# A change to a kernel

A Trainium2 kernel in raw Bass. Each change is traced through the code before it is run; then its result is given, and at the end why.

## The inputs

From the reference program:

~~~python
kernel_name = 'mk_dlrm_tower_d1_rec_r8_039e06'
~~~

The reference program's inputs, by name, type and shape:

~~~text
dense_ctx: float32 [512, 16]
ids: int32 [512, 32]
tbl_0: float32 [125000, 64]
tbl_1: float32 [1000, 64]
tbl_2: float32 [1250, 64]
tbl_3: float32 [125000, 64]
tbl_4: float32 [12500, 64]
tbl_5: float32 [1000, 64]
tbl_6: float32 [1000, 64]
tbl_7: float32 [1250, 64]
tbl_8: float32 [12500, 64]
tbl_9: float32 [1250, 64]
tbl_10: float32 [1250, 64]
tbl_11: float32 [125000, 64]
tbl_12: float32 [1250, 64]
tbl_13: float32 [1250, 64]
tbl_14: float32 [1000, 64]
tbl_15: float32 [1250, 64]
tbl_16: float32 [12500, 64]
tbl_17: float32 [1000, 64]
tbl_18: float32 [1000, 64]
tbl_19: float32 [1250, 64]
tbl_20: float32 [1000, 64]
tbl_21: float32 [12500, 64]
tbl_22: float32 [1250, 64]
tbl_23: float32 [12500, 64]
tbl_24: float32 [12500, 64]
tbl_25: float32 [1250, 64]
tbl_26: float32 [1250, 64]
tbl_27: float32 [1000, 64]
tbl_28: float32 [12500, 64]
tbl_29: float32 [1250, 64]
tbl_30: float32 [1250, 64]
tbl_31: float32 [1000, 64]
W_top1: float32 [272, 512]
b_top1: float32 [512]
W_top2: float32 [512, 256]
b_top2: float32 [256]
W_top3: float32 [256, 1]
L0_rec_W0: float32 [128, 1024]
L0_rec_b0: float32 [128]
L0_rec_W1: float32 [128, 4096]
L0_rec_b1: float32 [128]
~~~

## The kernel

This version passes the check below.

~~~python
from contextlib import ExitStack
import numpy as np
import concourse.bass as bass
from concourse import mybir
B, F, DE, H = 512, 32, 64, 128
P = 128
NC = B // P
HF = F // 2
NS = HF // 2
NX = HF * HF
NBK = 2 * NS
BW = HF + 4
NP = NBK * BW
NQ = 4
CW = NP // NQ
TB = HF + 1
NT = NBK // NQ * TB
NN = NT + 1
BP = P // 2
KB = 4
NK = BP // KB
NJ = NK // 2
KP = 2 * KB
XW = HF + NS
PPS = 2
F1, F2 = 512, 256
DC = 16
NG = 8
NDT = (NN + 3) // 4
NE = 9
VORDER = [*[("near", m) for m in range(HF)], *[("cross", m) for m in range(HF, F)],
          *[("near", m) for m in range(HF, F)], *[("cross", m) for m in range(HF)]]
XPAIR = {0: 0, 2: 1, 4: 2, 6: 3}
TURN = ((8, 4), (20, 5), (23, 6), (26, 7))
def coefficient_groups(j):
    return range(NE + 2 * j, min(NE + 2 * j + 2, NDT))
def bank_uses():
    uses = [("x", 0, g) for g in range(NG - 1)] + [("d", 0, n) for n in range(NE)] + [("x", 0, NG - 1)]
    for c in range(NC):
        for j in range(NJ):
            if c == 0:
                uses += [("d", 0, n) for n in coefficient_groups(j)]
            else:
                uses += [(layer, c - 1, 0) for layer, at in (("h1", 1), ("h2", 4), ("y", 7)) if at == j]
            if c < NC - 1 and j in XPAIR:
                uses.append(("x", c + 1, XPAIR[j]))
        if c < NC - 1:
            uses += [("x", c + 1, g) for _, g in TURN]
    return uses
def build(nc, ids, tables, near_a, near_b, cross_a, cross_b, w1t, w0z, b0, b1, ctxt, wt1, bt1, wt2, bt2, wt3, out):
    f32, i32 = mybir.dt.float32, mybir.dt.int32
    ALU, ACT = mybir.AluOpType, mybir.ActivationFunctionType
    with ExitStack() as ctx:
        def sb(name, shape, dt=f32):
            return ctx.enter_context(nc.sbuf_tensor(name, shape, dt))
        def sem(name):
            return ctx.enter_context(nc.semaphore(name))
        xt_n, u_n = BP * 2 * XW, CW * P
        U_AT = 2 * xt_n
        D_AT = U_AT + u_n
        MAIN_N = U_AT + 2 * u_n
        main = sb("main", [P, MAIN_N])
        XT = main[:, 0:U_AT].rearrange("p (c b m) -> p c b m", c=2, m=2 * XW)
        U = main[:, U_AT:MAIN_N].rearrange("p (c n h b) -> p c n h b", c=2, h=2, b=BP)
        W1T = main[:, U_AT:U_AT + F * H].rearrange("p (m o) -> p m o", m=F)
        near_at = U_AT + F * H
        NEAR, NEAR_B = [main[:, near_at + i * NQ * NN:near_at + (i + 1) * NQ * NN].rearrange("p (q n) -> p q n", q=NQ)
                        for i in range(2)]
        cross_at = near_at + 2 * NQ * NN
        CROSS, CROSS_B = [main[:, cross_at + i * NX:cross_at + (i + 1) * NX] for i in range(2)]
        assert cross_at + 2 * NX <= D_AT and NN <= CW
        D = main[:, D_AT:D_AT + NN * P].rearrange("p (n q m) -> p n q m", q=NQ, m=F)
        coef = sb("coef", [P, NN * H])
        DT = coef[:, :].rearrange("p (n o) -> p n o", o=H)
        FX = coef[:, 0:F * NX].rearrange("p (m n) -> p m n", m=F)
        def in_main(at, dims):
            return bass.AP(main[:, 0:1].tensor, at, [[MAIN_N, P]] + dims)
        def in_fx(at, dims):
            return bass.AP(coef[:, 0:1].tensor, at, [[NN * H, P]] + dims)
        PP = sb("PP", [P, PPS, KP, NP])
        W0Z = sb("W0Z", [P, 8, H])
        ZT = sb("ZT", [P, 2, P])
        XG = sb("XG", [P, F + 1, DE])
        WT1, WT1C, WT2 = sb("WT1", [P, 2, F1]), sb("WT1C", [DC, F1]), sb("WT2", [P, 4, F2])
        H1, H2, Y = sb("H1", [P, 4, P]), sb("H2", [P, 2, P]), sb("Y", [1, B])
        CTX = sb("CTX", [DC, B])
        ident = sb("ident", [P, P])
        idx = sb("idx", [P, NC, F], i32)
        b0s, b1s = sb("b0s", [P, 1]), sb("b1s", [P, 1])
        b64 = sb("b64", [P, 2])
        bt1s, bt2s, wt3s = sb("bt1s", [P, 4]), sb("bt2s", [P, 2]), sb("wt3s", [P, 2])
        psum = ctx.enter_context(nc.psum_tensor("psum", [P, 8, 512], f32))
        bank = [psum[:, i, :] for i in range(8)]
        ids_in, cross_in, near_in, small_in = sem("ids_in"), sem("cross_in"), sem("near_in"), sem("small_in")
        w1_in = [sem(f"w1_in{i}") for i in range(4)]
        w0z_in, mlp_in = sem("w0z_in"), sem("mlp_in")
        id_zero, id_done = sem("id_zero"), sem("id_done")
        gathered = [sem(f"gathered{i}") for i in range(NQ)]
        zeroed = sem("zeroed")
        cross_sum, near_sum, b_sum = sem("cross_sum"), sem("near_sum"), sem("b_sum")
        v_mm, v_ev = sem("v_mm"), sem("v_ev")
        moved = sem("moved")
        dt_mm = sem("dt_mm")
        pair_act, pair_dve = sem("pair_act"), sem("pair_dve")
        x_mm = sem("x_mm")
        xt_full, wrapped = sem("xt_full"), sem("wrapped")
        pp_ready, e_ready = sem("pp_ready"), sem("e_ready")
        t_mm, u_ev = sem("t_mm"), sem("u_ev")
        z_mm, z_ev = sem("z_mm"), sem("z_ev")
        h1_mm, h1_ev, h2_mm, h2_ev = sem("h1_mm"), sem("h1_ev"), sem("h2_mm"), sem("h2_ev")
        y_mm, y_ev, out_done = sem("y_mm"), sem("y_ev"), sem("out_done")
        pair_uses = bank_uses()
        pair_bank, pair_out, counts = {}, {}, {pair_act: 0, pair_dve: 0}
        for i, use in enumerate(pair_uses):
            by = pair_dve if use[0] == "d" and use[2] % 2 and use[2] < NE else pair_act
            counts[by] += 1
            pair_bank[use] = 4 + i % 2
            pair_out[use] = by, counts[by]
        pair_before = dict(zip(pair_uses[2:], pair_uses))
        def coefficient_slot(n):
            return coef[:, 4 * n * H:min(4 * n + 4, NN) * H]
        block = ctx.enter_context(nc.Block())
        @block.sync
        def _(sp):
            sp.dma_start(idx[:, :, :], ids).then_inc(ids_in, 16)
            for i in range(4):
                sp.dma_start(W1T[:, 8 * i:8 * i + 8, :], w1t[:, 8 * i:8 * i + 8, :]).then_inc(w1_in[i], 16)
                if i == 1:
                    sp.dma_start(CROSS, cross_a).then_inc(cross_in, 16)
                    sp.dma_start(CROSS_B, cross_b).then_inc(cross_in, 16)
            sp.dma_start(W0Z[:, :, :], w0z).then_inc(w0z_in, 16)
            sp.dma_start(WT1[:, :, :], wt1[0:2 * P, :].rearrange("(k p) n -> p k n", p=P)).then_inc(mlp_in, 16)
            sp.dma_start(WT1C[:, :], wt1[2 * P:, :]).then_inc(mlp_in, 16)
            sp.dma_start(WT2[:, :, :], wt2.rearrange("(k p) n -> p k n", p=P)).then_inc(mlp_in, 16)
            sp.wait_ge(y_ev, 1)
            sp.dma_start(out.rearrange("b o -> o b"), Y[:, :]).then_inc(out_done, 16)
            sp.wait_ge(out_done, 16)
        @block.gpsimd
        def _(pool):
            pool.memset(ident[:, :], 0.0).then_inc(id_zero, 1)
            pool.wait_ge(id_zero, 1)
            pool.affine_select(out=ident[:, :], in_=ident[:, :], compare_op=ALU.not_equal, fill=1.0, base=0,
                               pattern=[[-1, P]], channel_multiplier=1).then_inc(id_done, 1)
            pool.wait_ge(ids_in, 16)
            for c in range(NC):
                if c:
                    pool.wait_ge(wrapped, c)
                for f in range(F):
                    if c and f % 8 == 0:
                        pool.wait_ge(gathered[f // 8], 128 * c)
                    if c and f % 4 == 0:
                        pool.wait_ge(x_mm, NG * (c - 1) + f // 4 + 1)
                    pool.indirect_dma_start(
                        out=XG[:, f, :], out_offset=None, in_=tables[f],
                        in_offset=bass.IndirectOffsetOnAxis(ap=idx[:, c, f:f + 1], axis=0),
                    ).then_inc(gathered[f // 8], 16)
        @block.vector
        def _(dve):
            v = nc.vector
            ends = PP[:, :, :, :].rearrange("p s b (n w) -> p (s b) n w", w=BW)
            v.memset(ends[:, :, 0:1, BW - 1], 1.0).then_inc(zeroed, 1)
            v.memset(ends[:, :, 1:NBK, BW - 1], 0.0).then_inc(zeroed, 1)
            v.memset(NEAR[:, 1:NQ, NT:NN], 0.0).then_inc(zeroed, 1)
            dve.wait_ge(near_in, 48)
            for q, n in ((0, HF), (1, 0)):
                v.tensor_tensor(NEAR[:, q::2, n:NT], NEAR[:, q::2, n:NT], NEAR_B[:, q::2, n:NT], ALU.add).then_inc(near_sum, 1)
            dve.wait_ge(cross_in, 32)
            v.tensor_tensor(CROSS, CROSS, CROSS_B, ALU.add).then_inc(cross_sum, 1)
            dve.wait_ge(small_in, 96)
            v.tensor_scalar_mul(b64[:, 0:1], b0s[:, :], float(DE)).then_inc(b_sum, 1)
            v.tensor_scalar_mul(b64[:, 1:2], b1s[:, :], float(DE)).then_inc(b_sum, 1)
            def move(half, second):
                m0, base = (0, HF * NX) if half else (HF, 0)
                turn = 1 if half else -1
                for s in range(1 if second else 0, NS + 1):
                    if s == NS:
                        parts = (0, 4), (4, NS)
                    else:
                        cut = HF - s if half else s
                        parts = (0, cut), (cut, HF)
                    for j0, j1 in parts:
                        if j1 == j0:
                            continue
                        if s == NS:
                            q, n, step = 2 * half + j0 // 4, HF, TB
                        else:
                            q, n, step = 2 * half + s // 4, s % 4 * TB + j0, 1
                        d = in_main(D_AT + n * P + q * F + m0, [[step * P, j1 - j0], [1, HF]])
                        other = (j0 + turn * s) % HF
                        off = base + (other * NX + j0 * HF if second else j0 * NX + other * HF)
                        last = v.tensor_tensor(d, d, in_fx(off, [[NX + HF, j1 - j0], [1, HF]]), ALU.add)
                        if (s, j1) == (NS, NS):
                            last.then_inc(moved, 1)
                        yield
            def moves(half):
                yield from move(half, False)
                dve.wait_ge(moved, 3 - 2 * half)
                yield from move(half, True)
            def wrap_field(c):
                dve.wait_ge(gathered[0], 128 * (c + 1))
                v.tensor_copy(XG[:, F, :], XG[:, 0, :]).then_inc(wrapped, 1)
            def coefficients_out(n):
                if pair_out["d", 0, n][0] is pair_dve:
                    dve.wait_ge(dt_mm, n + 1)
                    slot = coefficient_slot(n)
                    v.tensor_copy(slot, bank[pair_bank["d", 0, n]][:, 0:slot.shape[1]]).then_inc(pair_dve, 1)
            dve.wait_ge(v_ev, F)
            for _ in moves(1):
                pass
            wrap_field(0)
            dve.wait_ge(v_ev, 2 * F)
            for _ in moves(0):
                pass
            for n in range(NE):
                coefficients_out(n)
            def repeat(c):
                dve.wait_ge(*pair_out["x", c, NG - 1])
                at = (c % 2) * xt_n
                v.tensor_copy(in_main(at, [[2 * XW, BP], [NS + F, 2], [1, NS]]),
                              in_main(at + HF, [[2 * XW, BP], [NS, 2], [1, NS]])).then_inc(xt_full, 1)
                dve.wait_ge(xt_full, c + 1)
            def products(c, j):
                n = NJ * c + j
                if n >= PPS:
                    dve.wait_ge(t_mm, 2 * (n - PPS + 1))
                pp = PP[:, n % PPS].rearrange("p b (s w) -> p b s w", w=BW)
                x0 = (c % 2) * xt_n + KP * j * 2 * XW + NS
                for g in range(2):
                    at = x0 + g * HF
                    v.tensor_tensor(pp[:, :, g * NS:(g + 1) * NS, 0:HF],
                                    in_main(at, [[2 * XW, KP], [0, NS], [1, HF]]),
                                    in_main(at, [[2 * XW, KP], [2 * g - 1, NS], [1, HF]]), ALU.mult)
                x = XT[:, c % 2, KP * j:KP * j + KP, NS:NS + F].rearrange("p b (g m) -> p b g m", g=2)
                v.tensor_tensor(pp[:, :, :, HF].rearrange("p b (g m) -> p b g m", g=2),
                                x[:, :, :, 0:NS], x[:, :, :, NS:HF], ALU.mult).then_inc(pp_ready, 1)
            for c in range(NC):
                repeat(c)
                for j in range(NJ):
                    products(c, j)
                    if j == NJ - 3 and c < NC - 1:
                        wrap_field(c + 1)
            for k in (1, 3):
                dve.wait_ge(h1_mm, 4 * (NC - 1) + k + 1)
                v.tensor_scalar(H1[:, k, :], bank[k][:, 0:P], bt1s[:, k:k + 1], 0.0, ALU.add, ALU.max).then_inc(h1_ev, 1)
            dve.wait_ge(h2_mm, 2 * NC)
            v.tensor_scalar(H2[:, 1, :], bank[5][:, 0:P], bt2s[:, 1:2], 0.0, ALU.add, ALU.max).then_inc(h2_ev, 1)
        @block.scalar
        def _(act):
            a = nc.scalar
            def copy(dst, src):
                return a.activation(dst, src, ACT.Copy)
            for dst, src in ((NEAR[:, :, 0:NT], near_a), (NEAR_B[:, :, 0:NT], near_b), (NEAR[:, 0, NT:NN], b0)):
                act.dma_start(dst, src).then_inc(near_in, 16)
            for dst, src in ((b0s[:, :], b0), (b1s[:, :], b1), (bt1s[:, :], bt1), (bt2s[:, :], bt2),
                             (wt3s[:, :], wt3), (CTX[:, :], ctxt)):
                act.dma_start(dst, src).then_inc(small_in, 16)
            for n, (what, m) in enumerate(VORDER):
                act.wait_ge(v_mm, n + 1)
                src = bank[n % 4]
                if what == "near":
                    copy(D[:, :, :, m].rearrange("p n q -> p q n"),
                         src[:, 0:NQ * NN].rearrange("p (q n) -> p q n", q=NQ)).then_inc(v_ev, 1)
                elif m < HF:
                    copy(FX[:, m, :], src[:, 0:NX]).then_inc(v_ev, 1)
                else:
                    copy(FX[:, m, :].rearrange("p (j a) -> p a j", a=HF),
                         src[:, 0:NX].rearrange("p (a j) -> p a j", a=HF)).then_inc(v_ev, 1)
            def dt_out(n):
                if pair_out["d", 0, n][0] is pair_act:
                    act.wait_ge(dt_mm, n + 1)
                    slot = coefficient_slot(n)
                    copy(slot, bank[pair_bank["d", 0, n]][:, 0:slot.shape[1]]).then_inc(pair_act, 1)
            def x_out(c, g):
                act.wait_ge(x_mm, NG * c + g + 1)
                src = bank[pair_bank["x", c, g]].rearrange("p (m b) -> p b m", m=4)
                xt = XT[:, c % 2]
                at = NS + 4 * g
                copy(xt[0:64, :, at:at + 4], src[0:64, 0:BP, :])
                n = 4 if g < NG - 1 else 3
                last = copy(xt[64:128, :, at + 1:at + 1 + n], src[64:128, BP:P, 0:n])
                if n == 3:
                    last = copy(xt[64:128, :, NS:NS + 1], src[64:128, BP:P, 3:4])
                last.then_inc(pair_act, 1)
            def e_columns(n):
                c, j = divmod(n, NJ)
                act.wait_ge(*pair_out["x", c, NG - 1])
                if n >= PPS:
                    act.wait_ge(t_mm, 2 * (n - PPS + 1))
                copy(PP[:, n % PPS].rearrange("p b (s w) -> p b s w", w=BW)[:, :, :, HF + 1:HF + 3],
                     XT[:, c % 2, KP * j:KP * j + KP, NS:NS + F].rearrange("p b (s w) -> p b s w", w=2)).then_inc(e_ready, 1)
            for g in range(NG - 1):
                x_out(0, g)
            for n in range(NE):
                dt_out(n)
            x_out(0, NG - 1)
            e_columns(0)
            e_columns(1)
            act.wait_ge(b_sum, 2)
            def moments_out(c, k):
                n = NK * c + k
                act.wait_ge(t_mm, n + 1)
                if c == 1 and k == 0:
                    act.wait_ge(dt_mm, NDT)
                if c >= 2 and k == 0:
                    act.wait_ge(z_mm, c - 1)
                copy(U[:, c % 2, :, :, KB * k:KB * k + KB].rearrange("p n h i -> p h n i"),
                     psum[:, 2 * (n % 2):2 * (n % 2) + 2, 0:KB * CW].rearrange("p h (i n) -> p h n i", i=KB)).then_inc(u_ev, 1)
            def z_out(c):
                act.wait_ge(z_mm, c + 1)
                a.activation(ZT[:, 1, :], bank[6][:, 0:P], ACT.Identity, bias=b64[:, 1:2]).then_inc(z_ev, 1)
                a.activation(ZT[:, 0, :], bank[7][:, 0:P], ACT.Identity, bias=b64[:, 0:1]).then_inc(z_ev, 1)
            def layer_out(c, j):
                if j == 1:
                    act.wait_ge(h1_mm, 4 * (c + 1))
                    for k in range(4):
                        last = a.activation(H1[:, k, :], bank[pair_bank["h1", c, 0]][:, k * P:k * P + P], ACT.Relu,
                                            bias=bt1s[:, k:k + 1])
                elif j == 4:
                    act.wait_ge(h2_mm, 2 * (c + 1))
                    for n in range(2):
                        last = a.activation(H2[:, n, :], bank[pair_bank["h2", c, 0]][:, n * P:n * P + P], ACT.Relu,
                                            bias=bt2s[:, n:n + 1])
                elif j == 7:
                    act.wait_ge(y_mm, c + 1)
                    last = copy(Y[:, P * c:P * c + P], bank[pair_bank["y", c, 0]][0:1, 0:P])
                else:
                    return
                last.then_inc(pair_act, 1)
            for c in range(NC):
                for j in range(NJ):
                    moments_out(c, 2 * j)
                    moments_out(c, 2 * j + 1)
                    if j < NJ - 2:
                        e_columns(NJ * c + j + 2)
                    if c == 0:
                        for n in coefficient_groups(j):
                            dt_out(n)
                    else:
                        layer_out(c - 1, j)
                    if c < NC - 1 and j in XPAIR:
                        x_out(c + 1, XPAIR[j])
                if c < NC - 1:
                    for _, g in TURN:
                        x_out(c + 1, g)
                    e_columns(NJ * (c + 1))
                    e_columns(NJ * (c + 1) + 1)
                z_out(c)
            for k in (0, 2):
                act.wait_ge(h1_mm, 4 * (NC - 1) + k + 1)
                a.activation(H1[:, k, :], bank[k][:, 0:P], ACT.Relu, bias=bt1s[:, k:k + 1]).then_inc(h1_ev, 1)
            act.wait_ge(h2_mm, 2 * (NC - 1) + 1)
            a.activation(H2[:, 0, :], bank[4][:, 0:P], ACT.Relu, bias=bt2s[:, 0:1]).then_inc(h2_ev, 1)
            act.wait_ge(y_mm, NC)
            copy(Y[:, B - P:B], bank[6][0:1, 0:P]).then_inc(y_ev, 1)
        @block.tensor
        def _(pe):
            mm, transpose = nc.tensor.matmul, nc.tensor.transpose
            for n, (what, m) in enumerate(VORDER):
                if n == 0:
                    pe.wait_ge(near_sum, 2)
                    pe.wait_ge(zeroed, 3)
                if n == HF:
                    pe.wait_ge(cross_sum, 1)
                if n < F and m % 8 == 0:
                    pe.wait_ge(w1_in[m // 8], 16)
                if n >= 4:
                    pe.wait_ge(v_ev, n - 3)
                pairs = CROSS if what == "cross" else NEAR.rearrange("p q n -> p (q n)")
                mm(bank[n % 4][:, 0:pairs.shape[1]], W1T[:, m, :], pairs, start=True, stop=True).then_inc(v_mm, 1)
            def coefficients(n):
                pe.wait_ge(*pair_out[pair_before["d", 0, n]])
                if n == 0:
                    pe.wait_ge(moved, 4)
                to = bank[pair_bank["d", 0, n]]
                for i in range(min(4, NN - 4 * n)):
                    last = transpose(to[:, i * P:(i + 1) * P], D[:, 4 * n + i].rearrange("p q m -> p (q m)"), ident[:, :])
                last.then_inc(dt_mm, 1)
            def x_group(c, g):
                if g == 0:
                    pe.wait_ge(gathered[0], 128 * (c + 1))
                if g % 2 and g < 7:
                    pe.wait_ge(gathered[g // 2 + 1], 128 * (c + 1))
                if g == 7:
                    pe.wait_ge(wrapped, c + 1)
                if (use := ("x", c, g)) in pair_before:
                    pe.wait_ge(*pair_out[pair_before[use]])
                for i in range(4):
                    last = transpose(bank[pair_bank[use]][:, i * P:(i + 1) * P],
                                     XG[:, 4 * g + i:4 * g + i + 2, :].rearrange("p f d -> p (f d)"), ident[:, :])
                last.then_inc(x_mm, 1)
            pe.wait_ge(id_done, 1)
            for g in range(NG - 1):
                x_group(0, g)
            for n in range(NE):
                coefficients(n)
            x_group(0, NG - 1)
            def moments(c, k):
                n = NK * c + k
                if k % 2 == 0:
                    pe.wait_ge(pp_ready, n // 2 + 1)
                    pe.wait_ge(e_ready, n // 2 + 1)
                if n == 0:
                    pe.wait_ge(v_ev, 2 * F)
                if n >= 2:
                    pe.wait_ge(u_ev, n - 1)
                for i in range(KB):
                    for q in range(NQ):
                        for h in range(2):
                            lo = BP * h
                            last = mm(bank[2 * (n % 2) + h][F * q:F * q + F, i * CW:i * CW + CW],
                                      XT[lo:lo + BP, c % 2, KB * k + i, NS:NS + F],
                                      PP[lo:lo + BP, n // 2 % PPS, k % 2 * KB + i, q * CW:q * CW + CW], start=True, stop=True)
                last.then_inc(t_mm, 1)
            def contract(c):
                if c:
                    pe.wait_ge(z_ev, 2 * c)
                z1, z0 = bank[6][:, 0:P], bank[7][:, 0:P]
                pe.wait_ge(u_ev, NK * (c + 1))
                if c == 0:
                    pe.wait_ge(w0z_in, 16)
                for n in range(8):
                    mm(z0, W0Z[:, n, :], U[:, c % 2, n // 2 * BW + TB + n % 2].rearrange("p h b -> p (h b)"),
                       start=n == 0, stop=n == 7)
                    yield
                for n in range(NN):
                    if c == 0 and n % 4 == 0:
                        pe.wait_ge(*pair_out["d", 0, n // 4])
                    at = n // TB * BW + n % TB if n < NT else BW - 1
                    last = mm(z1, DT[:, n, :], U[:, c % 2, at].rearrange("p h b -> p (h b)"), start=n == 0, stop=n == NN - 1)
                    if n == NN - 1:
                        last.then_inc(z_mm, 1)
                    yield
            def layer_1(c, k, to):
                if k == 0:
                    pe.wait_ge(z_ev, 2 * (c + 1))
                    if c == 0:
                        pe.wait_ge(mlp_in, 48)
                cols = slice(k * P, (k + 1) * P)
                mm(to, WT1[:, 0, cols], ZT[:, 0, :], start=True, stop=False)
                mm(to, WT1[:, 1, cols], ZT[:, 1, :], start=False, stop=False)
                mm(to, WT1C[:, cols], CTX[:, P * c:P * c + P], start=False, stop=True).then_inc(h1_mm, 1)
            def layer_2(n, to):
                for k in range(4):
                    last = mm(to, WT2[:, k, n * P:(n + 1) * P], H1[:, k, :], start=k == 0, stop=k == 3)
                last.then_inc(h2_mm, 1)
            def layer_3(to):
                for k in range(2):
                    last = mm(to, wt3s[:, k:k + 1], H2[:, k, :], start=k == 0, stop=k == 1)
                last.then_inc(y_mm, 1)
            def layers(c, j):
                if j in (1, 2):
                    if j == 1:
                        pe.wait_ge(*pair_out[pair_before["h1", c, 0]])
                    for k in (2 * j - 2, 2 * j - 1):
                        layer_1(c, k, bank[pair_bank["h1", c, 0]][:, k * P:k * P + P])
                elif j == 4:
                    pe.wait_ge(*pair_out[pair_before["h2", c, 0]])
                    pe.wait_ge(*pair_out["h1", c, 0])
                    for n in range(2):
                        layer_2(n, bank[pair_bank["h2", c, 0]][:, n * P:n * P + P])
                elif j == 7:
                    pe.wait_ge(*pair_out[pair_before["y", c, 0]])
                    pe.wait_ge(*pair_out["h2", c, 0])
                    layer_3(bank[pair_bank["y", c, 0]][0:1, 0:P])
            for c in range(NC):
                for j in range(NJ):
                    moments(c, 2 * j)
                    moments(c, 2 * j + 1)
                    if c == 0:
                        for n in coefficient_groups(j):
                            coefficients(n)
                    else:
                        layers(c - 1, j)
                    if c < NC - 1 and j in XPAIR:
                        x_group(c + 1, XPAIR[j])
                tiles = contract(c)
                if c < NC - 1:
                    for count, g in TURN:
                        for _ in range(count):
                            next(tiles, None)
                        x_group(c + 1, g)
                for _ in tiles:
                    pass
            for k in range(4):
                layer_1(NC - 1, k, bank[k][:, 0:P])
            pe.wait_ge(h1_ev, 4)
            for n in range(2):
                layer_2(n, bank[4 + n][:, 0:P])
            pe.wait_ge(h2_ev, 2)
            layer_3(bank[6][0:1, 0:P])
def kernel(**inputs):
    import concourse.bacc as bacc
    from concourse.bass_utils import run_bass_kernel_spmd
    a = {n: np.asarray(x) for n, x in inputs.items()}
    w0 = a["L0_rec_W0"].reshape(H, F, F)
    i, j = [], []
    for q in range(NQ):
        g = q // 2
        for block in range(4):
            s = 4 * (q % 2) + block
            for n, shift in [(n, s) for n in range(HF)] + [(s, NS)]:
                i.append(HF * g + n)
                j.append(HF * g + (n + (shift if g else -shift)) % HF)
    arrays = {
        "ids": a["ids"].reshape(NC, P, F).transpose(1, 0, 2),
        **{f"tbl_{f}": a[f"tbl_{f}"] for f in range(F)},
        "near_a": w0[:, i, j].reshape(H, NQ, NT), "near_b": w0[:, j, i].reshape(H, NQ, NT),
        "cross_a": w0[:, :HF, HF:].reshape(H, NX), "cross_b": w0[:, HF:, :HF].transpose(0, 2, 1).reshape(H, NX),
        "w1t": a["L0_rec_W1"].reshape(H, F, H).transpose(2, 1, 0),
        "w0z": w0.reshape(H, F, 4, 8).transpose(2, 1, 3, 0).reshape(P, 8, H),
        "b0": a["L0_rec_b0"].reshape(H, 1), "b1": a["L0_rec_b1"].reshape(H, 1),
        "ctxt": a["dense_ctx"].T, "wt1": a["W_top1"], "bt1": a["b_top1"].reshape(4, P).T,
        "wt2": a["W_top2"], "bt2": a["b_top2"].reshape(2, P).T, "wt3": a["W_top3"].reshape(2, P).T,
    }
    arrays = {n: np.ascontiguousarray(x) for n, x in arrays.items()}
    nc = bacc.Bacc("TRN2", target_bir_lowering=False, num_devices=1)
    d = {n: nc.dram_tensor(f"in_{n}", x.shape, mybir.dt.from_np(x.dtype), kind="ExternalInput").ap()
         for n, x in arrays.items()}
    out = nc.dram_tensor("out", (B, 1), mybir.dt.float32, kind="ExternalOutput").ap()
    build(nc, d["ids"], [d[f"tbl_{f}"] for f in range(F)], d["near_a"], d["near_b"], d["cross_a"], d["cross_b"],
          d["w1t"], d["w0z"], d["b0"], d["b1"], d["ctxt"], d["wt1"], d["bt1"], d["wt2"], d["bt2"], d["wt3"], out)
    r = run_bass_kernel_spmd(nc, [{f"in_{n}": x for n, x in arrays.items()}], core_ids=[0])
    return r.results[0]["out"]
~~~

## The check

Each version is built for the chip and then run in the instruction-level simulator with its race detector on. The run must end, and the outputs must be finite and agree with the reference within bounds. A version can fail by a data race, a semaphore race, a deadlock, NaN or inf, wrong values, a read of memory that it has not written, or a refusal by the build. The simulator fills memory that was never written with NaN and refuses most reads of bytes that still belong to an earlier tile.

## Change 1, to the kernel above

~~~diff
--- before.py
+++ after.py
@@ -148,8 +148,10 @@
                 for f in range(F):
                     if c and f % 8 == 0:
                         pool.wait_ge(gathered[f // 8], 128 * c)
-                    if c and f % 4 == 0:
-                        pool.wait_ge(x_mm, NG * (c - 1) + f // 4 + 1)
+                    if c == 0 and f % 4 == 0 and f >= 12:
+                        pool.wait_ge(v_mm, 2 * (f - 8))
+                    if c and f % 8 == 0:
+                        pool.wait_ge(x_mm, NG * c + f // 4 - 2)
                     pool.indirect_dma_start(
                         out=XG[:, f, :], out_offset=None, in_=tables[f],
                         in_offset=bass.IndirectOffsetOnAxis(ap=idx[:, c, f:f + 1], axis=0),
~~~

### Trace

1. The diff has one hunk, in the gpsimd gather loop.
- Removed: `pool.wait_ge(x_mm, NG * (c - 1) + f // 4 + 1)` at every f % 4 == 0 for c ≥ 1.
- Added: `pool.wait_ge(v_mm, 2 * (f - 8))` for c == 0 and f = 12, 16, ..., 28.
- Added: `pool.wait_ge(x_mm, NG * c + f // 4 - 2)` for c ≥ 1 and f = 0, 8, 16, 24.
- Touched: semaphores `v_mm` and `x_mm`, buffer `XG`, and indirectly `gathered` and `wrapped`.

2. The `v_mm` wait, c = 0. Values: f=12 needs 8, f=16 needs 16, f=20 needs 24, f=24 needs 32, f=28 needs 40. VORDER has 64 entries, so `v_mm` reaches 64. Can the VORDER matmuls depend on a gather? They wait on `near_sum`, `zeroed`, `cross_sum`, `w1_in` and `v_ev`. The DVE produces the first three before `wrap_field(0)`, and ScalarE's `v_ev` copies wait only on `v_mm`. None of these needs `gathered`, so all five values are reached. `v_mm` is incremented by 1, by matmuls only, and the Trainium skill ("PSUM — Partial Sum Buffer") states that matmuls complete in program order, so each count names one set of matmuls. This wait only delays the gathers.

3. What `x_mm` counts. `x_group(c, g)` ends in `last.then_inc(x_mm, 1)`. PE issues the groups as x(0,0..6), x(0,7), then for each c the groups x(c+1,0..3) at j = 0, 2, 4, 6 through `XPAIR`, and x(c+1,4..7) through `TURN`. So x(c,g) brings `x_mm` to 8c + g + 1, which agrees with `act.wait_ge(x_mm, NG * c + g + 1)` in `x_out`. Group g reads `XG[:, 4 * g + i:4 * g + i + 2, :]` for i = 0..3, which is fields 4g to 4g+4.

4. The new `x_mm` values for c = 1: f=0 gives 8+0−2 = 6, f=8 gives 8, f=16 gives 10, f=24 gives 12. The old ones for these f were 1, 3, 5, 7. The new ones are larger, and two of them exceed 8, the total for chunk 0.

5. Is the write-after-read on `XG` still covered without the waits at f = 4, 12, 20, 28? For c = 1, fields 0..7 were last read by x(0,0) and x(0,1), needing `x_mm` ≥ 2; the wait is 6. Fields 8..15 were read by groups 1 to 3, needing 4; the wait is 8. Fields 16..31 need at most 8; the waits are 10 and 12. The DVE's read of field 0 is covered by the unchanged `pool.wait_ge(wrapped, c)`. The overwrites remain ordered after their readers.

6. Are the new values reachable? c = 1, f = 0: 6 is x(0,5), which needs only chunk-0 gathers; reachable. f = 8: 8 is x(0,7), which waits `wrapped` ≥ 1 and the bank of `("d", 0, 7)`; these depend on chunk 0 and the setup; reachable. Fields 0..15 of chunk 1 are then issued, so `gathered[0]` and `gathered[1]` reach 256 (8 DMAs × 16 per chunk, two chunks).

7. c = 1, f = 16 needs 10, which is x(1,1). x(1,0) waits `gathered[0]` ≥ 256, and x(1,1) has `g % 2 and g < 7`, so it waits `gathered[1 // 2 + 1]` = `gathered[1]` ≥ 256. Both are supplied by step 6. The moments and coefficient groups ahead of them on PE at j = 0..2 do not involve chunk-1 gathers beyond those of `gathered[0]`. The count reaches 10, and fields 16..23 are issued, taking `gathered[2]` to 256.

8. c = 1, f = 24 needs 12, which is x(1,3). x(1,2) at j = 4 has no `gathered` wait and brings `x_mm` to 11. x(1,3) at j = 6 waits `gathered[3 // 2 + 1]` = `gathered[2]` ≥ 256, supplied by step 7. So 12 is reached, and fields 24..31 are issued. `gathered[3]` is first needed by x(1,5), `5 // 2 + 1` = 3, in `TURN` after j = 7, behind x(1,3) on PE. The chain is tight, but it has no cycle.

9. Data check on that chain: x(1,1) reads fields 4..8, covered by `gathered[0]` and `[1]`; x(1,2) reads 8..12; x(1,3) reads 12..16, covered by `gathered[2]`; x(1,4) reads 16..20; x(1,5) reads 20..24 behind `gathered[3]`. Every read follows its gather.

10. c = 2: values 14, 16, 18, 20. 14 is x(1,5), which needs chunk-1 gathers only. `wrapped` ≥ 2 comes from `wrap_field(1)` at c = 0, j = 5, needing `gathered[0]` ≥ 256, issued early. 16 is x(1,7); 18 is x(2,1), needing `gathered[1]` ≥ 384, issued before that wait; 20 is x(2,3), needing `gathered[2]` ≥ 384, likewise. x(2,0) waits for fields issued after 14, which PE passed in the previous `TURN`.

11. c = 3: values 22, 24, 26, 28, all within the total of 32. `wrap_field(3)` at c = 2, j = 5 waits `gathered[0]` ≥ 512, whose gathers need `x_mm` ≥ 22, x(2,5), issued in chunk 1's `TURN`; no dependence on that DVE point. The waits `pool.wait_ge(gathered[f // 8], 128 * c)` are unchanged and keep chunks apart on each semaphore.

12. No race, unreachable count or cycle was found; the change only delays gathers. The riskiest new point is the wait for x(c,3) at f = 24, closed by `pe.wait_ge(gathered[g // 2 + 1], 128 * (c + 1))`, which for g = 3 needs only fields 16..23, already issued. The version should pass.

Verdict before the run: it passes the check (chance of passing: 92 in 100).

### Result

The version passed the check. It also gave the right result on a Trainium2 chip.

## Why change 1 passed

A near version deadlocked:

~~~text
DeadlockException: Deadlock detected!
simulate(): machine quiescent with 20 timeline(s) still parked — deadlock:
  core 0 I-1751: parked on SemWait { wait: SyncWait { sync_type: semaphore, id: 113, ant_name: Some("gathered1"), wait_mode: sem_ge_imm, wait_value: Some(256), wait_reg: None }, receive_overhead_ns: 12 }
  core 0 I-219: parked on SemWait { wait: SyncWait { sync_type: semaphore, id: 126, ant_name: Some("x_mm"), wait_mode: sem_ge_imm, wait_value: Some(10), wait_reg: None }, receive_overhead_ns: 8 }
[cut]
~~~

From that version to this one:

~~~diff
--- before.py
+++ after.py
@@ -151,6 +151,6 @@
                     if c == 0 and f % 4 == 0 and f >= 12:
                         pool.wait_ge(v_mm, 2 * (f - 8))
-                    if c and f % 4 == 0:
-                        pool.wait_ge(x_mm, NG * c + f // 4 - 1)
+                    if c and f % 8 == 0:
+                        pool.wait_ge(x_mm, NG * c + f // 4 - 2)
                     pool.indirect_dma_start(
                         out=XG[:, f, :], out_offset=None, in_=tables[f],
~~~

The change only delays gathers, so it could break by a cycle between the gpsimd queue and `x_group`. The rule comes from the code. x(c,g) brings `x_mm` to 8c+g+1, and `pe.wait_ge(gathered[g // 2 + 1], 128 * (c + 1))` holds odd groups below 7 until a full set of 8 fields has landed. A gather may therefore never wait for the group that needs its own set.

With `f % 8 == 0` and `NG * c + f // 4 - 2`, chunk 1 waits for 6, 8, 10 and 12 at f = 0, 8, 16 and 24. The first fatal values are 9, 10, 12 and 14. The waits also cover the earlier readers of `XG`, which need 2, 4, 6 and 8.

The near version, with `f % 4 == 0` and `- 1`, waits at f = 12 for 8+3−1 = 10, which is x(1,1). That group needs `gathered[1]` ≥ 256, but fields 12..15 are not yet issued, so the count stops at 128+4·16 = 192. The message shows both waits: I-1751 on `gathered1` 256, likely PE, and I-219 on `x_mm` 10, likely the gather loop, although `x_out(1, 1)` waits for the same value.

The trace in hindsight. Steps 6 to 8 decided it: each new `x_mm` value was matched to its group and to that group's `gathered` wait. The counts recompute correctly.

Two uses of "only" are false. Step 6 says x(0,5) "needs only chunk-0 gathers"; it also waits on `pair_out` of x(0,3), a ScalarE copy, and on `id_done`. Step 10 says x(1,5) "needs chunk-1 gathers only"; it also waits on `pair_out` of x(1,3). Neither adds a cycle.

Step 12 named f = 24 as riskiest; f = 8 and f = 16 have the same margin of one spare count, and the near version broke on `gathered[1]`. No step rested on left-out lines.

To carry over. When a producer's wait on a consumer's count is raised into the current chunk, map each value to the consumer group that supplies it. Then check that the group's own wait, and every wait ahead of it on its engine, needs no DMA issued after that point, above all for waits placed inside a set of DMAs that share one semaphore.
